# A change to a kernel

A Trainium2 kernel in raw Bass. Each change is traced through the code before it is run; then its result is given, and at the end why.

## The inputs

From the reference program:

~~~python
kernel_name = 'mk_adaln_attn_ffn_d2_seqx_r8_2f8465'
~~~

The reference program's inputs, by name, type and shape:

~~~text
x: float32 [16, 128, 128]
itok_B_0_7: int32 [16]
fside_Bx2_0: float32 [16, 2]
condB_angle: float32 [16]
condB_zX: float32 [16]
condB_zY: float32 [16]
condB_zR: float32 [16]
itok_B_0_2: int32 [16]
L0_cond_weight: float32 [8, 128, 128]
L0_cond_bias: float32 [8, 128]
L0_attn_W_key: float32 [16, 128, 64]
L0_attn_W_query: float32 [16, 128, 64]
L0_attn_W_values: float32 [16, 128, 64]
L0_attn_W_output: float32 [16, 64, 128]
L0_attn_Bias_key: float32 [16, 64]
L0_attn_Bias_query: float32 [16, 64]
L0_attn_Bias_values: float32 [16, 64]
L0_attn_Bias_output: float32 [128]
L0_ffn_Wqkv: float32 [6, 128, 3072]
L0_ffn_q_scale: float32 [6, 64]
L0_ffn_k_scale: float32 [6, 64]
L0_ffn_Wo: float32 [6, 1024, 128]
L0_ffn_ln_g: float32 [6, 128]
L0_ffn_ln_b: float32 [6, 128]
L0_ffn_W1: float32 [6, 128, 682]
L0_ffn_b1: float32 [6, 682]
L0_ffn_W2: float32 [6, 341, 128]
L0_ffn_b2: float32 [6, 128]
L1_attn_Wq: float32 [128, 128]
L1_attn_Wk: float32 [128, 128]
L1_attn_Wv: float32 [128, 256]
L1_attn_Wg: float32 [128, 256]
L1_attn_Wgk1: float32 [128, 16]
L1_attn_Wgk2: float32 [16, 128]
L1_attn_bgk2: float32 [128]
L1_attn_Wo: float32 [256, 128]
L1_attn_rms_w: float32 [64]
L1_cond2_expert_wi: float32 [4, 128, 512]
L1_cond2_expert_wo: float32 [4, 512, 128]
L1_cond2_share_wi: float32 [3, 128, 512]
L1_cond2_share_wo: float32 [3, 512, 128]
L1_cond2_gate_vecs: float32 [3, 4]
L1_cond2_gate_w1: float32 [512, 128]
L1_cond2_gate_w2: float32 [128, 4]
L1_ffn_Wg: float32 [128, 8]
L1_ffn_bg: float32 [8]
L1_ffn_W1: float32 [8, 128, 128]
L1_ffn_b1: float32 [8, 128]
L1_ffn_W2: float32 [8, 128, 128]
L1_ffn_b2: float32 [8, 128]
~~~

## The kernel

This version passes the check below. Parts that the changes do not touch are left out, as marked.

~~~python
from contextlib import ExitStack
import numpy as np
import concourse.bass as bass
from concourse import mybir
F32 = mybir.dt.float32
BF16 = mybir.dt.bfloat16
I32 = mybir.dt.int32
ALU = mybir.AluOpType
ACT = mybir.ActivationFunctionType
AX = mybir.AxisListType
B = 16
P = 128
N = B * P
HALF = P // 2
CH = 4
CW = CH * P
NCH = B // CH
HEADS, HD = 16, 64
GROUPS = 4
GH = HEADS // GROUPS
GV = GH * HD
TICKS = B * GROUPS
# ... lines 23 to 42 left out
GLH, GLK, GLV, RANK = 4, 32, 64, 16
GATE_NORM = 16.0
GLA_STEPS = 6 + 3 + 1 + 2 * CH
TYPES, F, FJ, NEXP = 3, 512, 4, 7
E_FREE, E_DOWN = 2, 10
ME = 8
D_PREP, D_QKV, D_NORM, D_ROPE, D_TURN, D_V, D_SCORE, D_EXP, D_REC, D_PROB, D_OUT, D_PROJ = 1, 2, 3, 4, 5, 6, 6, 7, 8, 9, 10, 11
R_CB, R_LNG, R_LNB, R_B2, R_MB1, R_GK, R_BO = 0, 8, 14, 20, 26, 34, 35
R_B1 = 36
ROWS = R_B1 + 6 * DEPTH
def runs(kind, u, delay):
    t = u - delay
# ... lines 55 to 61 stand in the diff
        for u in range(BODY):
# ... lines 63 to 68 stand in the diff
        self.x_loaded = sem("x_loaded")
        self.small_loaded = sem("small_loaded")
        self.rows_zeroed = sem("rows_zeroed")
        self.x_turned = sem("x_turned")
        self.x_state = sem("x_state")
        self.cond_turned = sem("cond_turned")
        self.cond_state = sem("cond_state")
        self.l0bias_loaded = sem("l0bias_loaded")
        self.consts_set = sem("consts_set")
        self.wqkv_loaded = sem("wqkv_loaded")
        self.wo_loaded = sem("wo_loaded")
# ... lines 80 to 83 left out
        self.wffn_loaded = sem("wffn_loaded")
# ... lines 85 to 113 left out
        self.lf_bias = sem("lf_bias")
        self.lf_h = sem("lf_h")
# ... lines 116 to 190 left out
class AttentionSemaphores:
    def __init__(self, sem):
# ... lines 193 to 198 left out
        self.normed = sem("attn_normed")
        self.roped_c = sem("attn_roped_c")
# ... lines 201 to 209 left out
        self.exp_ready = sem("attn_exp_ready")
        self.rec_ready = sem("attn_rec_ready")
# ... lines 212 to 215 left out
        self.p_scaled = sem("attn_p_scaled")
        self.oT_moved = sem("attn_oT_moved")
        self.y_ready = sem("attn_y_ready")
        self.added = sem("attn_added")
def build(nc, d, out):
    with ExitStack() as ctx:
# ... lines 222 to 225 left out
        bank = [ctx.enter_context(nc.psum_tensor(f"bank{i}", [P, 512], F32)) for i in range(6)]
# ... lines 227 to 241 left out
        ropec = sb("ropec", [P, 2, HD])
        ropes = sb("ropes", [P, 2, HD])
# ... lines 244 to 249 left out
        wv = sb("wv", [P, HEADS * HD])
        wo = sb("wo", [P, HEADS * HD // P, P])
# ... lines 252 to 257 left out
        bv = sb("bv", [P, HEADS * HD])
        qkscale = sb("qkscale", [P, DEPTH, 2, HD])
        tabc = sb("tabc", [P, 2, HD])
        tabs = sb("tabs", [P, 2, HD])
# ... lines 262 to 268 left out
        qn = [qn_pair[:, i, :] for i in range(2)]
        t1_pair = sb("t1_pair", [P, 2, 512])
        t1 = [t1_pair[:, i, :] for i in range(2)]
# ... lines 272 to 277 left out
        negmax = [sb(f"negmax{i}", [P, GH]) for i in range(2)]
        rowmax = [sb(f"rowmax{i}", [P, GH]) for i in range(2)]
        pr = [sb(f"pr{i}", [P, 512]) for i in range(2)]
        sums = [sb(f"sums{i}", [P, GH]) for i in range(2)]
        rec = [sb(f"rec{i}", [P, GH]) for i in range(2)]
        pT = [sb(f"pT{i}", [P, 512]) for i in range(2)]
        on = [sb(f"on{i}", [P, GV]) for i in range(2)]
        oT = [sb(f"oT{i}", [P, HEADS * HD]) for i in range(2)]
# ... lines 286 to 308 left out
        xc, xq, xn = t1, t2, qr
        xv, xr = ssc[0][:, 0:CH], ssc[1][:, 0:CH]
        gl = qn
# ... lines 312 to 314 left out
        mask_wide, pick_wide = t1[0][:, 0:P], oT[1][0:ME, 0:ME * P]
# ... lines 316 to 326 left out
        gsum, gep, gen_, gq1 = qn[0], qn[1], qr[0], qr[1]
# ... lines 328 to 348 left out
        e_h = t1
# ... lines 350 to 355 left out
        m_src, m_g, m_h = sq[0], t2, qn
# ... lines 357 to 364 left out
        def heads(ap):
            return ap.rearrange("p (h e) -> p h e", e=HD)
        def over(ap, shape, axis):
            return ap.unsqueeze(axis).to_broadcast(shape)
        @block.sync
        def _(sp):
# ... lines 371 to 392 left out
            for i, w in enumerate(("L0_attn_W_query", "L0_attn_W_key")):
                for g in range(GROUPS):
                    sp.dma_start(heads(wqk[:, g, i, :]), d[w][g * GH:(g + 1) * GH].rearrange("n e h -> e n h"))\
# ... lines 396 to 424 left out
            def load_attention(src_qkv):
                for i in range(2):
                    sp.dma_start(wqk[:, :, i, :], src_qkv[:, i * HEADS * HD:(i + 1) * HEADS * HD]
                                 .rearrange("e (g n) -> e g n", g=GROUPS)).then_inc(s.wqkv_loaded, 16)
                sp.dma_start(wv[:, :], src_qkv[:, 2 * HEADS * HD:3 * HEADS * HD]).then_inc(s.wqkv_loaded, 16)
            def load_wo(src):
                sp.dma_start(wo[:, :, :], src.rearrange("(c p) e -> p c e", p=P)).then_inc(s.wo_loaded, 16)
            def load_ffn(up, dn):
                sp.dma_start(w1[:, :], up).then_inc(s.wffn_loaded, 16)
                sp.dma_start(w2[:, 0:2, :], dn[0:2 * P, :].rearrange("(j p) e -> p j e", p=P))\
                    .then_inc(s.wffn_loaded, 16)
                sp.dma_start(w2[0:FCH[2][1], 2, :], dn[2 * P:INNER, :]).then_inc(s.wffn_loaded, 16)
            load_ffn(d["L0_ffn_W1"][0], d["L0_ffn_W2"][0])
            sp.wait_ge(a.v_ready, TICKS)
# ... lines 439 to 461 left out
            with sp.Fori(1, DEPTH) as l:
                def of_layer(name):
                    return d[name][bass.ds(l, 1)].rearrange("l e n -> (l e) n")
                sp.wait_ge(a.v_ready, (l + 1) * TICKS)
# ... lines 466 to 479 left out
        def starts(kind, u):
            t = u - D_PREP
            return t // GROUPS if runs(kind, u, D_PREP) and t % GROUPS == 0 else None
        def ends(kind, u):
            t = u - D_PROJ
            return t // GROUPS if runs(kind, u, D_PROJ) and t % GROUPS == GROUPS - 1 else None
        def pe_tick(pe, local):
            src = xs if local else ys
            def tick(kind, u, n, q, i):
                t = u - D_PROB
                if runs(kind, u, D_PROB):
                    pe.wait_ge(a.p_scaled, n + t + 1)
                    if reused(kind, t, 1):
                        pe.wait_ge(a.pT_moved, n + t)
                    for h in range(GH):
# ... lines 495 to 497 left out
                if b is not None:
                    pe.wait_ge(a.oT_moved, n + u - D_PROJ + 1)
                    if runs(kind, u - 1, D_V):
# ... lines 501 to 506 left out
                if runs(kind, u, D_TURN):
                    pe.wait_ge(a.qr_ready, n + t + 1)
                    if reused(kind, t, 1):
# ... lines 510 to 514 left out
                if runs(kind, u, D_V):
                    g = t % GROUPS
                    if reused(kind, t, 1):
                        pe.wait_ge(a.v_moved, n + t)
                    if ends(kind, u) is not None:
                        pe.wait_ge(a.added, q + ends(kind, u) + 1)
# ... lines 521 to 523 left out
                if b is not None and not local:
                    pe.wait_ge(s.wsel_ready, q + b + 1)
                    if runs(kind, u, D_EXP):
                        pe.wait_ge(a.exp_ready, n + u - D_EXP + 1)
# ... lines 528 to 530 left out
                if runs(kind, u, D_SCORE):
                    pe.wait_ge(a.qkT_moved, n + t + 1)
                    if reused(kind, t, 1):
                        pe.wait_ge(a.exp_ready, n + t)
                    if b is not None and not local:
                        pe.wait_ge(s.ys_ready, q + b + 1)
                    st = qkT[t % 2]
                    if local:
                        for r in range(2):
                            pe.matmul(sc_ps[:, r, :].rearrange("p (a k) -> p a k", a=2), ident16[:, :],
                                      over(local_mask[:, :], [P, 2, P], 1), start=True, stop=False,
                                      skip_group_check=True)
                    for pair in range(2):
                        for r in range(2):
                            mm = pe.matmul(sc_ps[:, r, pair * P:(pair + 1) * P],
                                           st[r * HD:(r + 1) * HD, pair * P:(pair + 1) * P],
                                           st[r * HD:(r + 1) * HD, (2 + pair) * P:(3 + pair) * P],
                                           start=not local, stop=True, skip_group_check=True)
                    mm.then_inc(a.sc_ready, 1)
                t = u - D_QKV
                if runs(kind, u, D_QKV):
                    g = t % GROUPS
                    if g == 0:
                        if local:
# ... lines 555 to 557 left out
                    if reused(kind, t, 2):
                        pe.wait_ge(a.normed if local else a.qr_ready, n + t - 1)
# ... lines 560 to 562 left out
                t = u - D_PROB
                if runs(kind, u, D_PROB):
                    pe.wait_ge(a.pT_moved, n + t + 1)
                    pe.wait_ge(a.v_moved, n + t + 1)
                    if reused(kind, t, 1):
                        pe.wait_ge(a.oT_moved, n + t)
                    for h in range(GH):
                        at, row, col = (h % 2 * 2 + h // 2) * P, h % 2 * HD, h // 2 * P
                        mm = pe.matmul(oT_ps[row:row + HD, col:col + P], vt[t % GROUPS][:, h * HD:(h + 1) * HD],
                                       pT[t % 2][:, at:at + P], start=True, stop=True)
                    mm.then_inc(a.o_ready, 1)
# ... lines 574 to 585 stand in the diff
                    dve.wait_ge(a.roped_s, n + t + 1)
                    if reused(kind, t, 2):
# ... lines 588 to 593 stand in the diff
                        dve.wait_ge(a.rs_ready, n + t + 1)
                        if reused(kind, t, 2):
                            dve.wait_ge(a.roped_s, n + t - 1)
                        dve.tensor_tensor(heads(qn[t % 2][:, :]), heads(qk_ps[t % 2][:, :]),
                                          over(rs[t % 2][:, :], [P, 8, HD], 2), ALU.mult).then_inc(a.normed, 1)
                    else:
                        dve.wait_ge(a.qk_ready, n + t + 1)
                        if reused(kind, t, 2):
                            dve.wait_ge(a.qkT_ready, n + t - 1)
                        dve.tensor_tensor(qr[t % 2][:, :], qk_ps[t % 2][:, :],
                                          bqk[:, t % GROUPS, :, :].rearrange("p i n -> p (i n)"),
                                          ALU.add).then_inc(a.qr_ready, 1)
                t = u - D_NORM
                if runs(kind, u, D_NORM) and local:
                    dve.wait_ge(a.squared, n + t + 1)
                    dve.tensor_reduce(ss[t % 2][:, :], heads(sq[t % 2][:, :]), AX.X, ALU.add).then_inc(a.summed, 1)
                    if reused(kind, t, 2):
                        dve.wait_ge(a.rs_ready, n + t - 1)
# ... lines 612 to 617 stand in the diff
                    at = bass.ds((2 * i + b) * P, P)
                    if local:
                        dve.tensor_tensor(ZT[:, at], y_ps, ZT[:, at], ALU.add).then_inc(a.added, 1)
                    else:
                        dve.scalar_tensor_tensor(XT[:, at], y_ps, cols[:, R_BO:R_BO + 1], XT[:, at],
                                                 ALU.add, ALU.add).then_inc(a.added, 1)
                t = u - D_V
                if runs(kind, u, D_V) and not local:
                    dve.wait_ge(a.v_ready, n + t + 1)
                    if reused(kind, t, GROUPS):
                        dve.wait_ge(a.o_ready, n + t - GROUPS + 1)
# ... lines 629 to 631 left out
                if runs(kind, u, D_SCORE):
# ... lines 633 to 636 left out
                    if reused(kind, t, 2):
                        dve.wait_ge(a.exp_ready, n + t - 1)
                    if local:
                        dve.tensor_reduce(by_head[0], sc, AX.X, ALU.max, negate=True).then_inc(a.negmax_ready, 1)
                    else:
                        on_all = lambda m: m[:, :].unsqueeze(1).unsqueeze(1).to_broadcast([P, 2, 2, P])
                        dve.tensor_tensor(sc, sc, on_all(keep), ALU.mult).then_inc(a.kept, 1)
                        dve.wait_ge(a.kept, n + t + 1)
                        dve.tensor_tensor(sc, sc, on_all(fill), ALU.add).then_inc(a.filled, 1)
                        dve.wait_ge(a.filled, n + t + 1)
                        dve.tensor_reduce(by_head[1], sc, AX.X, ALU.max).then_inc(a.maxed, 1)
# ... lines 648 to 659 stand in the diff
                t = u - D_EXP
                if runs(kind, u, D_EXP):
                    act.wait_ge(a.negmax_ready, n + t + 1)
                    if reused(kind, t, 4):
                        act.wait_ge(a.pT_ready, n + t - 3)
                    if reused(kind, t, 2):
                        act.wait_ge(a.rec_ready, n + t - 1)
                    for h in range(GH):
                        ex = act.activation(pr[t % 4][:, h * P:(h + 1) * P], sc_ps[:, h // 2, h % 2 * P:(h % 2 + 1) * P],
                                            ACT.Exp, bias=negmax[t % 2][:, h:h + 1],
                                            scale=1.0 if local else HD ** -0.5, accum_out=sums[t % 2][:, h:h + 1])
                    ex.then_inc(a.exp_ready, 1)
                b = starts(kind, u)
                if b is not None and not local:
# ... lines 674 to 679 left out
                if runs(kind, u, D_NORM) and local:
                    act.wait_ge(a.qk_ready, n + t + 1)
                    if reused(kind, t, 2):
# ... lines 683 to 685 left out
                if runs(kind, u, D_PROB):
                    act.wait_ge(a.pT_ready, n + t + 1)
                    if reused(kind, t, 2):
# ... lines 689 to 691 left out
                if runs(kind, u, D_V) and local:
                    act.wait_ge(a.v_ready, n + t + 1)
                    if reused(kind, t, GROUPS):
# ... lines 695 to 697 left out
                if runs(kind, u, D_OUT):
                    act.wait_ge(a.o_ready, n + t + 1)
                    if t % GROUPS == 0 and reused(kind, t, 2 * GROUPS):
# ... lines 701 to 704 left out
                if runs(kind, u, D_TURN):
                    act.wait_ge(a.qkT_ready, n + t + 1)
                    if reused(kind, t, 2):
# ... lines 708 to 710 left out
                if b is not None and local:
# ... lines 712 to 716 left out
            return tick
        def pool_tick(pool, local, l=None):
            def tick(kind, u, n, q, i):
                b = starts(kind, u)
                if b is not None and not local:
                    if kind != "first" or b >= 2:
                        pool.wait_ge(s.ys_ready, q + b - 1)
                    who = pool.value_load(subject[0:1, bass.ds(2 * i + b, 1)], min_val=0, max_val=SUBJ - 1)
                    pool.tensor_copy(wsel[:, b % 2, :], condT[:, bass.ds(who, 1), :]).then_inc(s.wsel_ready, 1)
                t = u - D_REC
                if runs(kind, u, D_REC):
                    pool.wait_ge(a.rec_ready, n + t + 1)
                    p = pr[t % 4][:, :].rearrange("p (h k) -> p h k", h=GH)
                    pool.tensor_tensor(p, p, over(rec[t % 2][:, :], [P, GH, P], 2), ALU.mult).then_inc(a.p_scaled, 1)
                t = u - D_ROPE
                if runs(kind, u, D_ROPE) and local:
                    if kind == "first" and t == 0:
                        pool.wait_ge(s.tables_ready, l * 3 + 3)
                    pool.wait_ge(a.normed, n + t + 1)
                    if reused(kind, t, 2):
                        pool.wait_ge(a.qr_ready, n + t - 1)
                    pool.tensor_tensor(t2[t % 2][:, :].rearrange("p (i h f e) -> p i h f e", i=2, h=GH, f=2),
                                       qn[t % 2][:, :].rearrange("p (i h f e) -> p i h f e", i=2, h=GH, f=2)
                                       [:, :, :, ::-1, :],
                                       over(tabs[:, :, :].rearrange("p i (f e) -> p i f e", f=2),
                                            [P, 2, GH, 2, HD // 2], 2), ALU.mult).then_inc(a.roped_s, 1)
                t = u - D_NORM
                if runs(kind, u, D_NORM) and local:
                    pool.wait_ge(a.clamped, n + t + 1)
                    if reused(kind, t, 2):
                        pool.wait_ge(a.normed, n + t - 1)
                    pool.tensor_tensor(rs[t % 2][:, :], ssc[t % 2][:, :], neg_half[:, 0:8], ALU.pow)\
                        .then_inc(a.rs_ready, 1)
            return tick
        def images(eng, tick):
            def chunks_of(b):
                with eng.Fori(1, RG_BODIES) as i:
                    for u in range(RG_BODY):
                        tick("steady", u, b * RG_BODIES + i, b)
            for u in range(RG_BODY):
                tick("first", u, 0, 0)
            chunks_of(0)
            with eng.Fori(1, B) as b:
                for u in range(RG_BODY):
                    tick("turn", u, b * RG_BODIES, b)
                chunks_of(b)
            for u in range(RG_PROD):
                tick("last", u, B * RG_BODIES, B)
        def in_turn(kind, u, delay):
            return kind in ("steady", "turn") or runs(kind, u, delay)
        def by_row(ap):
            return ap.rearrange("p (r w) -> p r w", r=RG_ROWS)
        def y_arguments(eng, kind, u, n):
            if kind != "first":
                eng.wait_ge(s.rg_hat, n + u - RG_BODY + 1)
            done = s.rg_yarg_first if u == 0 else s.rg_yarg
            eng.tensor_tensor(by_row(rg_uy[u]), over(minus_index[:, :], [P, RG_ROWS, P], 1),
                              over(rg_yrow[:, bass.ds((n + u) * RG_ROWS, RG_ROWS)], [P, RG_ROWS, P], 2), ALU.add)\
                .then_inc(done, 1)
        def pe_image(pe):
            def tick(kind, u, m, b):
# ... lines 778 to 788 left out
            return tick
        def dve_image(dve):
            def tick(kind, u, m, b):
# ... lines 792 to 810 left out
            return tick
        def act_image(act):
            def tick(kind, u, m, b):
# ... lines 814 to 829 left out
            return tick
        def pool_image(pool):
            def tick(kind, u, m, b):
                n = m * RG_BODY
                if kind != "last":
# ... lines 835 to 838 left out
                    pool.tensor_tensor(by_row(rg_ux[u]), over(rg_xcol[:, bass.ds(b * P, P)], [P, RG_ROWS, P], 1),
                                       over(rg_xrow[:, bass.ds((n + u) * RG_ROWS, RG_ROWS)], [P, RG_ROWS, P], 2),
                                       ALU.add).then_inc(s.rg_xarg, 1)
            return tick
        def shift_in(act, c, l):
            act.wait_ge(a.added, l * B + B + CH * (c + 1))
            lo = ZT[0:HALF, c * CW:(c + 1) * CW]
            hi = ZT[HALF:P, c * CW:(c + 1) * CW].rearrange("p (b t) -> p b t", b=CH)
            if c >= 2:
                act.wait_ge(s.lf_centred, l * NCH + c - 1)
            act.copy(xf[c % 2][0:HALF, :], lo).then_inc(s.lf_shifted, 1)
# ... lines 850 to 856 stand in the diff
                    pe.wait_ge(s.lf_centred, l * NCH + c)
                pe.matmul(qk_ps[0][:, :], mean_w[:, :], xf[c % 2][:, :], start=True, stop=True)\
                    .then_inc(s.lf_mean, 1)
            def var(c):
                pe.wait_ge(s.lf_squared, l * NCH + c + 1)
                if c >= 1:
                    pe.wait_ge(s.lf_normed, l * NCH + c)
                for j in range(CH):
                    mm = pe.matmul(qk_ps[1][:, j:j + 1], xq[c % 2][:, j * P:(j + 1) * P], mean_w[:, 0:1],
                                   start=True, stop=True)
                mm.then_inc(s.lf_var, 1)
            def spread(c):
                pe.wait_ge(s.lf_rstd, l * NCH + c + 1)
                for j in range(CH):
                    mm = pe.transpose(qk_ps[1][:, j * P:(j + 1) * P], xr[:, j:j + 1].to_broadcast([P, P]), ident[:, :])
                mm.then_inc(s.lf_spread, 1)
            def hidden(c, j):
                k = 3 * c + j
                o, w = FCH[j]
                if j == 0:
                    pe.wait_ge(s.lf_xn, l * NCH + c + 1)
                if k >= 2:
                    pe.wait_ge(s.lf_gated, l * 12 + k - 1)
                pe.matmul(bank[2 + k % 2][0:w, :], w1[:, o:o + w], xn[c % 2][:, :], start=True, stop=True)
                pe.matmul(bank[4 + k % 2][0:w, :], w1[:, INNER + o:INNER + o + w], xn[c % 2][:, :],
                          start=True, stop=True).then_inc(s.lf_h, 1)
            def down(c):
                if c >= 1:
                    pe.wait_ge(s.lf_state, l * NCH + c)
                for j, (o, w) in enumerate(FCH):
# ... lines 887 to 906 stand in the diff
                if c >= 2:
                    dve.wait_ge(s.lf_squared, l * NCH + c - 1)
                    dve.wait_ge(s.lf_normed, l * NCH + c - 1)
                dve.tensor_tensor(xc[c % 2][:, :], xf[c % 2][:, :], qk_ps[0][:, :], ALU.subtract)\
                    .then_inc(s.lf_centred, 1)
            def vareps(c):
                dve.wait_ge(s.lf_var, l * NCH + c + 1)
                if c >= 1:
                    dve.wait_ge(s.lf_rstd, l * NCH + c)
                dve.tensor_scalar(xv, qk_ps[1][:, 0:CH], LN_EPS, None, ALU.add).then_inc(s.lf_vareps, 1)
            def norm(c):
                dve.wait_ge(s.lf_spread, l * NCH + c + 1)
                dve.wait_ge(s.lf_centred, l * NCH + c + 1)
                dve.tensor_tensor(xc[c % 2][:, :], xc[c % 2][:, :], qk_ps[1][:, :], ALU.mult).then_inc(s.lf_normed, 1)
                dve.wait_ge(s.lf_normed, l * NCH + c + 1)
                if c >= 2:
                    dve.wait_ge(s.lf_h, l * 12 + 3 * (c - 1))
                dve.tensor_scalar(xn[c % 2][:, :], xc[c % 2][:, :], cols[:, bass.ds(l + R_LNG, 1)],
                                  cols[:, bass.ds(l + R_LNB, 1)], ALU.mult, ALU.add).then_inc(s.lf_xn, 1)
            def gate(c, j):
                k = 3 * c + j
                w = FCH[j][1]
                dve.wait_ge(s.lf_gelu, l * 12 + k + 1)
                if c >= 2 and j == 0:
                    dve.wait_ge(s.lf_y, l * NCH + c - 1)
                dve.scalar_tensor_tensor(hg[c % 2][j][0:w, :], bank[2 + k % 2][0:w, :],
                                         cols[0:w, bass.ds(l + R_B1 + DEPTH * j, 1)], gl[k % 2][0:w, :],
                                         ALU.add, ALU.mult).then_inc(s.lf_gated, 1)
            def state(c):
# ... lines 936 to 955 stand in the diff
                if c >= 2:
                    act.wait_ge(s.lf_var, l * NCH + c - 1)
                act.activation(xq[c % 2][:, :], xc[c % 2][:, :], ACT.Square).then_inc(s.lf_squared, 1)
            def gelu(c, j):
                k = 3 * c + j
                w = FCH[j][1]
                act.wait_ge(s.lf_h, l * 12 + k + 1)
                if k >= 2:
# ... lines 964 to 986 stand in the diff
            return ap.rearrange("p (b t) -> p b t", b=CH)
        def gla_pe(pe, c):
            at = bass.ds(c * CW, CW)
            pe.matmul(bank[0][:, :], lap[:, :], XT[:, at], start=True, stop=True).then_inc(s.g_lapx, 1)
            pe.wait_ge(s.g_src, c + 1)
            pe.matmul(bank[1][:, :], gwq[:, :], gsrc[:, :], start=True, stop=True).then_inc(s.g_qk, 1)
            pe.matmul(bank[2][:, :], gwk[:, :], gsrc[:, :], start=True, stop=True).then_inc(s.g_qk, 1)
            pe.matmul(bank[3][0:RANK, :], gwl1[:, :], gsrc[:, :], start=True, stop=True).then_inc(s.g_low, 1)
            pe.wait_ge(s.g_low_moved, c + 1)
            pe.matmul(bank[0][:, :], gwl2[:, :], glow[:, :], start=True, stop=True).then_inc(s.g_decay, 1)
            def products(j):
# ... lines 998 to 1043 left out
        def gla_dve(dve, c):
            at = bass.ds(c * CW, CW)
            seqs = bass.ds(c * CH, CH)
# ... lines 1047 to 1052 left out
            ge, gn, gl_, gy = xf[0], xf[1], t1[0], t1[1]
# ... lines 1054 to 1060 left out
            ordered(dve.tensor_tensor(seqs_of(gy[:, :]), seqs_of(x), over(diffuse[:, 2, seqs], [P, CH, P], 2), ALU.mult))
            ordered(dve.tensor_tensor(gy[:, :], gy[:, :], gn[:, :], ALU.mult))
            ordered(dve.tensor_tensor(seqs_of(ge[:, :]), seqs_of(ge[:, :]), over(diffuse[:, 1, seqs], [P, CH, P], 2),
                                      ALU.mult))
            dve.wait_ge(s.g_lapx, c + 1)
            ordered(dve.tensor_tensor(seqs_of(gl_[:, :]), seqs_of(bank[0][:, :]), over(diffuse[:, 0, seqs], [P, CH, P], 2),
# ... lines 1067 to 1094 left out
            def masked(j):
# ... lines 1096 to 1099 left out
                dve.tensor_tensor(ga[j % 2][:, :].rearrange("p (h c t) -> p h c t", h=GLH, c=2),
                                  scores[:, j % 2, :].rearrange("p (c h t) -> p h c t", h=GLH, c=2),
                                  over(gmask[:, :].rearrange("p (c t) -> p c t", c=2), [P, GLH, 2, HALF], 1),
# ... lines 1103 to 1105 left out
            for j in range(CH):
# ... lines 1107 to 1115 left out
                dve.tensor_tensor(by_head(gon[j % 2]), by_head(g_o_ps[j % 2][:, 0:GLH * GLV]),
                                  over(grs[j % 2][:, :], [P, GLH, GLV], 2), ALU.mult).then_inc(s.g_o_read, 1)
# ... lines 1118 to 1121 left out
                dve.tensor_tensor(by_head(gout[j % 2][:, :]), by_head(gon[j % 2]),
                                  over(rmsw[:, :], [P, GLH, GLV], 1), ALU.mult).then_inc(s.g_gated, 1)
# ... lines 1124 to 1126 left out
        def gla_act(act, c):
            ge, gn, gl_ = xf[0], xf[1], t1[0]
# ... lines 1129 to 1197 left out
        def gate_dve(dve):
# ... lines 1199 to 1209 left out
            ordered(dve.tensor_tensor(tw, tw, over(typem[:, :], [P, TYPES, 4], 2), ALU.subtract))
# ... lines 1211 to 1214 left out
            ordered(dve.reciprocal(typem[:, :], typem[:, :]))
            ordered(dve.tensor_tensor(tw, tw, over(typem[:, :], [P, TYPES, 4], 2), ALU.mult))
# ... lines 1217 to 1220 left out
            for i in range(2):
                ordered(dve.tensor_tensor(pick[:, 0:B * TYPES].rearrange("p (b t) -> p b t", b=B), is_type[:, :, :],
                                          over(typew[:, i:i + 11:5], [P, B, TYPES], 1), ALU.mult))
# ... lines 1224 to 1246 left out
            ordered(dve.reciprocal(gate_max[:, :], gate_max[:, :]))
            ordered(dve.tensor_scalar(gate_p[:, :], gate_p[:, :], gate_max[:, :], None, ALU.mult))
            dve.tensor_tensor(gate_diag[:, :].rearrange("p (b k) -> p b k", b=B), over(gate_p[:, :], [B, B, 4], 1),
                              over(ident[0:B, 0:B], [B, B, 4], 2), ALU.mult).then_inc(s.e_gate_diag, 1)
# ... lines 1251 to 1260 left out
        def experts_pe(pe, i):
# ... lines 1262 to 1272 left out
            def down(u, x):
                job = i * 10 + u * 5 + x
                parity = (u * 5 + x) % 2
                pe.wait_ge(s.e_relu, job + 1 + E_FREE)
                if x == 0:
                    pe.wait_ge(s.e_moved, i * 2 + u - 1 + E_FREE)
                w = e_sel[u][:, (2 + x) * F:(3 + x) * F].rearrange("p (j e) -> p j e", j=FJ) if x < 2 else down_of(2 + x)
                for j in range(FJ):
                    mm = pe.matmul(bank[2 + u][:, 0:P], w[:, j, :], e_h[parity][:, j * P:(j + 1) * P],
                                   start=(x == 0 and j == 0), stop=(x == 4 and j == FJ - 1))
                mm.then_inc(s.e_down, 1)
            jobs = [(u, x) for u in range(2) for x in range(5)]
            up(*jobs[0])
            for n, job in enumerate(jobs):
                if n + 1 < len(jobs):
                    up(*jobs[n + 1])
                down(*job)
        def experts_relu(eng, i, mine):
            for u in range(2):
                for x in range(5):
# ... lines 1293 to 1295 left out
                    eng.wait_ge(s.e_up, job + 1)
                    eng.wait_ge(s.e_relu, job + E_FREE)
                    eng.wait_ge(s.e_down, job - 1 + E_DOWN)
                    if x <= 1:
                        eng.wait_ge(s.e_scaled, i * 2 + u + 1)
                    if mine:
                        eng.tensor_scalar(e_h[parity][:, :], bank[parity][:, :], e_scale[u][:, x:x + 1], 0.0,
                                          ALU.mult, ALU.max).then_inc(s.e_relu, 1)
                    else:
                        eng.activation(e_h[parity][:, :], bank[parity][:, :], ACT.Relu,
                                       scale=e_scale[u][:, x:x + 1]).then_inc(s.e_relu, 1)
                if mine:
                    eng.wait_ge(s.e_down, i * 10 + u * 5 + 5 + E_DOWN)
                    eng.tensor_copy(ZT[:, bass.ds((i * 2 + u) * P, P)], bank[2 + u][:, 0:P]).then_inc(s.e_moved, 1)
# ... lines 1310 to 1346 left out
        def moe_dve(dve, c):
# ... lines 1348 to 1356 left out
            ordered(dve.tensor_tensor(by_seq(m_logits[:, :]), by_seq(bank[0][:, 0:CH * ME]),
                                      over(m_gate_b[:, :], [P, CH, ME], 1), ALU.add))
            ordered(dve.tensor_reduce(m_max[:, :], by_seq(m_logits[:, :]), AX.X, ALU.max))
            dve.tensor_tensor(by_seq(m_logits[:, :]), by_seq(m_logits[:, :]), over(m_max[:, :], [P, CH, ME], 2),
                              ALU.is_equal).then_inc(s.m_equal, 1)
            dve.wait_ge(s.m_equal, c + 1)
            ordered(dve.tensor_tensor(by_seq(m_logits[:, :]), by_seq(m_logits[:, :]), over(m_rank[:, :], [P, CH, ME], 1),
# ... lines 1364 to 1366 left out
            dve.tensor_tensor(by_seq(m_hot[:, :]), by_seq(m_logits[:, :]), over(m_max[:, :], [P, CH, ME], 2),
# ... lines 1368 to 1385 left out
        def _(pe):
# ... lines 1387 to 1400 left out
            pe.wait_ge(s.cond_state, 4)
            pe.wait_ge(s.x_state, NCH)
            pe.wait_ge(s.wqkv_loaded, 16 * 9)
            pe.wait_ge(s.wo_loaded, 16)
            attention_pass(pe, pe_tick(pe, False), 0, 0)
            pe.wait_ge(a.added, B)
            pe.wait_ge(s.rg_consts, 1)
            pe.wait_ge(a.qkT_moved, TICKS)
            images(pe, pe_image(pe))
            pe.wait_ge(s.rg_summed, B * RG_CHUNKS)
            pe.wait_ge(s.rg_consts, 9)
# ... lines 1412 to 1419 stand in the diff
            with pe.Fori(0, NCH) as c:
                gla_pe(pe, c)
            gate_pe(pe)
            pe.sem_inc(s.e_down, E_DOWN)
            with pe.Fori(0, B // 2) as i:
                experts_pe(pe, i)
            pe.wait_ge(s.m_loaded, 16 * 6)
            with pe.Fori(0, NCH) as c:
                moe_pe(pe, c)
            pe.wait_ge(s.m_added, NCH)
            for c in range(NCH):
# ... lines 1431 to 1437 left out
        def _(dve):
# ... lines 1439 to 1462 left out
            attention_pass(dve, dve_tick(dve, False), 0, 0)
# ... lines 1464 to 1491 left out
            dve.wait_ge(s.rg_tables, B + 1)
            images(dve, dve_image(dve))
            for of_local in (a.summed, a.clamped, a.normed, a.roped_c):
                dve.sem_inc(of_local, TICKS)
            with dve.Fori(0, DEPTH) as l:
                if_scale = qkscale[:, bass.ds(l, 1), :, :].rearrange("p l i e -> p (l i) e")
                dve.tensor_tensor(tabc[:, :, :], ropec[:, :, :], if_scale, ALU.mult).then_inc(s.tables_ready, 1)
                for f in range(2):
                    mine, other = slice(f * HD // 2, (f + 1) * HD // 2), slice((1 - f) * HD // 2, (2 - f) * HD // 2)
                    dve.tensor_tensor(tabs[:, :, mine], ropes[:, :, mine], if_scale[:, :, other], ALU.mult)\
                        .then_inc(s.tables_ready, 1)
# ... lines 1503 to 1510 stand in the diff
                dve.tensor_tensor(XT[:, at], XT[:, at], ZT[:, at], ALU.add).then_inc(s.x_final, 1)
            dve.wait_ge(s.x_final, NCH)
            dve.wait_ge(s.g_loaded, 16 * 15)
            with dve.Fori(0, NCH) as c:
                gla_dve(dve, c)
            gate_dve(dve)
            dve.wait_ge(s.e_scales, 1)
            dve.sem_inc(s.e_relu, E_FREE)
            dve.sem_inc(s.e_moved, E_FREE)
            with dve.Fori(0, B // 2) as i:
                experts_scale(dve, i)
# ... lines 1522 to 1524 left out
            with dve.Fori(0, NCH) as c:
                moe_dve(dve, c)
            dve.wait_ge(s.m_added, NCH)
            for c in range(NCH):
                dve.wait_ge(s.out_turned, c + 1)
                dve.tensor_copy(ZT[:, c * CW:(c + 1) * CW], qk_ps[c % 2][:, :]).then_inc(s.out_ready, 1)
        @block.scalar
        def _(act):
            attention_pass(act, act_tick(act, False), 0, 0)
            act.wait_ge(s.rg_tables, 1)
            act.activation(wave[:, :, :], phase[:, :, :], ACT.Sin).then_inc(s.rg_wave, 1)
            images(act, act_image(act))
# ... lines 1537 to 1544 stand in the diff
            gate_act(act)
            with act.Fori(0, B // 2) as i:
                experts_relu(act, i, 0)
            with act.Fori(0, NCH) as c:
                moe_act(act, c)
        @block.gpsimd
        def _(pool):
            pool.memset(neg_half[:, :], -0.5).then_inc(s.consts_set, 1)
            pool.wait_ge(s.ids_loaded, 16)
            pool.wait_ge(s.cond_state, 4)
            attention_pass(pool, pool_tick(pool, False), 0, 0)
            pool.wait_ge(s.rg_tables, B + 1)
            images(pool, pool_image(pool))
# ... lines 1558 to 1565 stand in the diff
            with pool.Fori(0, B // 2) as i:
                experts_pool(pool, i)
def constants():
    f = np.float32
    tok = np.arange(P)
    half = np.arange(0, HD, 2, dtype=np.float64)
    freqs = tok[:, None] / 10000.0 ** (half / HD)[None, :]
    scale = ((half + 0.4 * HD) / (1.4 * HD))[None, :] ** ((tok - P // 2) / (WINDOW // 2))[:, None]
    two = lambda t: np.concatenate([t, t], 1)
    qk = np.stack([8.0 * two(scale), 1.0 / two(scale)], 1)
    sign = np.where(np.arange(HD) < HD // 2, -1.0, 1.0)
    lag = tok[:, None] - tok[None, :]
# ... lines 1578 to 1580 left out
    return {
# ... lines 1582 to 1590 left out
        "c_fill": np.where(lag < 0, f(FILL) * f(HD ** 0.5), 0).astype(f),
# ... lines 1592 to 1611 left out
~~~

## The check

Each version is built for the chip and then run in the instruction-level simulator with its race detector on. The run must end, and the outputs must be finite and agree with the reference within bounds. A version can fail by a data race, a semaphore race, a deadlock, NaN or inf, wrong values, a read of memory that it has not written, or a refusal by the build. The simulator fills memory that was never written with NaN and refuses most reads of bytes that still belong to an earlier tile. The race detector takes semaphore waits and drains, with what follows from them, as order. Queue order serves between TensorE's matmuls and transposes, except in the row-tile case below; on another engine it does not order a compute instruction's write after an earlier compute instruction's read, whatever the distance. It also counts as data races, when nothing orders them, two engines on one PSUM bank and 32-partition quadrant, reads included; two matmuls from different row tiles of one tiling mode into one bank and quadrant; and two Pool instructions in which different Q7 cores both read or both write the same 16 partitions, the cores being counted from each operand's start partition. A wait on an engine's compute instruction covers its earlier compute instructions. Most reads of SBUF or PSUM bytes last written under another tensor's name are refused, padding included.

## Change 1, to the kernel above

~~~diff
--- before.py
+++ after.py
@@ -55,7 +55,7 @@
     return kind == "steady" or (kind == "first" and t >= 0) or (kind == "last" and t < 0)
 def reused(kind, t, back):
     return kind != "first" or t >= back
-def attention_pass(eng, tick, ticks, seqs):
+def attention_pass(eng, tick, ticks, seqs, ahead=None):
     for u in range(2 * BODY):
         tick("first", u, ticks, seqs, 0)
     with eng.Fori(2, TICKS // BODY) as i:
@@ -63,6 +63,8 @@
             tick("steady", u, ticks + i * BODY, seqs + i * 2, i)
     for u in range(D_PROJ):
         tick("last", u, ticks + TICKS, seqs + B, TICKS // BODY)
+        if ahead:
+            ahead(u)
 class Semaphores:
     def __init__(self, sem):
         self.const_loaded = sem("const_loaded")
@@ -574,12 +576,6 @@
             return tick
         def dve_tick(dve, local):
             def tick(kind, u, n, q, i):
-                t = u - D_REC
-                if runs(kind, u, D_REC):
-                    dve.wait_ge(a.exp_ready, n + t + 1)
-                    if reused(kind, t, 2):
-                        dve.wait_ge(a.p_scaled, n + t - 1)
-                    dve.reciprocal(rec[t % 2][:, :], sums[t % 2][:, :]).then_inc(a.rec_ready, 1)
                 t = u - D_TURN
                 if runs(kind, u, D_TURN) and local:
                     dve.wait_ge(a.roped_c, n + t + 1)
@@ -588,6 +584,12 @@
                         dve.wait_ge(a.qkT_ready, n + t - 1)
                     dve.tensor_tensor(qr[t % 2][:, :], t1[t % 2][:, :], t2[t % 2][:, :], ALU.add)\
                         .then_inc(a.qr_ready, 1)
+                t = u - D_REC
+                if runs(kind, u, D_REC):
+                    dve.wait_ge(a.exp_ready, n + t + 1)
+                    if reused(kind, t, 2):
+                        dve.wait_ge(a.p_scaled, n + t - 1)
+                    dve.reciprocal(rec[t % 2][:, :], sums[t % 2][:, :]).then_inc(a.rec_ready, 1)
                 t = u - D_ROPE
                 if runs(kind, u, D_ROPE):
                     if local:
@@ -612,6 +614,12 @@
                     dve.wait_ge(a.summed, n + t + 1)
                     dve.tensor_scalar(ssc[t % 2][:, :], ss[t % 2][:, :], L2_EPS, None, ALU.max)\
                         .then_inc(a.clamped, 1)
+                t = u - D_ROPE
+                if runs(kind, u, D_ROPE) and local:
+                    dve.wait_ge(a.normed, n + t + 1)
+                    dve.tensor_tensor(t1[t % 2][:, :].rearrange("p (i h e) -> p i h e", i=2, h=GH),
+                                      qn[t % 2][:, :].rearrange("p (i h e) -> p i h e", i=2, h=GH),
+                                      over(tabc[:, :, :], [P, 2, GH, HD], 2), ALU.mult).then_inc(a.roped_c, 1)
                 b = ends(kind, u)
                 if b is not None:
                     dve.wait_ge(a.y_ready, q + b + 1)
@@ -648,12 +656,6 @@
                         dve.wait_ge(a.maxed, n + t + 1)
                         dve.tensor_scalar(negmax[t % 2][:, :], rowmax[t % 2][:, :], -HD ** -0.5, None, ALU.mult)\
                             .then_inc(a.negmax_ready, 1)
-                t = u - D_ROPE
-                if runs(kind, u, D_ROPE) and local:
-                    dve.wait_ge(a.normed, n + t + 1)
-                    dve.tensor_tensor(t1[t % 2][:, :].rearrange("p (i h e) -> p i h e", i=2, h=GH),
-                                      qn[t % 2][:, :].rearrange("p (i h e) -> p i h e", i=2, h=GH),
-                                      over(tabc[:, :, :], [P, 2, GH, HD], 2), ALU.mult).then_inc(a.roped_c, 1)
             return tick
         def act_tick(act, local):
             def tick(kind, u, n, q, i):
@@ -850,7 +852,6 @@
             act.copy(xf[c % 2][HALF:P, :].rearrange("p (b t) -> p b t", b=CH)[:, :, 1:P], hi[:, :, 0:P - 1])\
                 .then_inc(s.lf_shifted, 1)
         def ffn_pe(pe, l):
-            pe.wait_ge(s.wffn_loaded, l * 48 + 48)
             def mean(c):
                 pe.wait_ge(s.lf_shifted, l * (2 * NCH) + 2 * (c + 1))
                 if c >= 1:
@@ -887,20 +888,27 @@
                     pe.wait_ge(s.lf_gated, l * 12 + 3 * c + j + 1)
                     mm = pe.matmul(scores[:, 0, :], w2[0:w, j, :], hg[c % 2][j][0:w, :], start=(j == 0), stop=(j == 2))
                 mm.then_inc(s.lf_y, 1)
-            mean(0)
-            var(0)
-            spread(0)
-            for c in range(NCH):
-                if c + 1 < NCH:
-                    mean(c + 1)
-                hidden(c, 0)
-                hidden(c, 1)
-                if c + 1 < NCH:
-                    var(c + 1)
-                hidden(c, 2)
-                if c + 1 < NCH:
-                    spread(c + 1)
-                down(c)
+            def ahead(u):
+                if u == 5:
+                    mean(0)
+                if u == 7:
+                    var(0)
+                if u == 8:
+                    spread(0)
+            def rest():
+                pe.wait_ge(s.wffn_loaded, l * 48 + 48)
+                for c in range(NCH):
+                    if c + 1 < NCH:
+                        mean(c + 1)
+                    hidden(c, 0)
+                    hidden(c, 1)
+                    if c + 1 < NCH:
+                        var(c + 1)
+                    hidden(c, 2)
+                    if c + 1 < NCH:
+                        spread(c + 1)
+                    down(c)
+            return ahead, rest
         def ffn_dve(dve, l):
             def centre(c):
                 dve.wait_ge(s.lf_mean, l * NCH + c + 1)
@@ -936,20 +944,26 @@
                 dve.wait_ge(s.lf_y, l * NCH + c + 1)
                 dve.scalar_tensor_tensor(ZT[:, c * CW:(c + 1) * CW], scores[:, 0, :], cols[:, bass.ds(l + R_B2, 1)],
                                          ZT[:, c * CW:(c + 1) * CW], ALU.add, ALU.add).then_inc(s.lf_state, 1)
-            centre(0)
-            vareps(0)
-            norm(0)
-            for c in range(NCH):
-                if c + 1 < NCH:
-                    centre(c + 1)
-                gate(c, 0)
-                gate(c, 1)
-                if c + 1 < NCH:
-                    vareps(c + 1)
-                gate(c, 2)
-                if c + 1 < NCH:
-                    norm(c + 1)
-                state(c)
+            def ahead(u):
+                if u == 5:
+                    centre(0)
+                if u == 7:
+                    vareps(0)
+                if u == 8:
+                    norm(0)
+            def rest():
+                for c in range(NCH):
+                    if c + 1 < NCH:
+                        centre(c + 1)
+                    gate(c, 0)
+                    gate(c, 1)
+                    if c + 1 < NCH:
+                        vareps(c + 1)
+                    gate(c, 2)
+                    if c + 1 < NCH:
+                        norm(c + 1)
+                    state(c)
+            return ahead, rest
         def ffn_act(act, l):
             def square(c):
                 act.wait_ge(s.lf_centred, l * NCH + c + 1)
@@ -964,23 +978,35 @@
                     act.wait_ge(s.lf_gated, l * 12 + k - 1)
                 act.activation(gl[k % 2][0:w, :], bank[4 + k % 2][0:w, :], ACT.Gelu,
                                bias=gate_b[0:w, j:j + 1]).then_inc(s.lf_gelu, 1)
-            shift_in(act, 0, l)
-            square(0)
-            act.wait_ge(s.lf_bias, l + 1)
-            for c in range(NCH):
-                if c + 1 < NCH:
-                    shift_in(act, c + 1, l)
-                gelu(c, 0)
-                if c + 1 < NCH:
-                    square(c + 1)
-                gelu(c, 1)
-                gelu(c, 2)
+            def ahead(u):
+                if u == 4:
+                    shift_in(act, 0, l)
+                if u == 6:
+                    square(0)
+            def rest():
+                act.wait_ge(s.lf_bias, l + 1)
+                for c in range(NCH):
+                    if c + 1 < NCH:
+                        shift_in(act, c + 1, l)
+                    gelu(c, 0)
+                    if c + 1 < NCH:
+                        square(c + 1)
+                    gelu(c, 1)
+                    gelu(c, 2)
+            return ahead, rest
         def ffn_pool(pool, l):
-            for c in range(NCH):
+            def rstd(c):
                 pool.wait_ge(s.lf_vareps, l * NCH + c + 1)
                 if c >= 1:
                     pool.wait_ge(s.lf_spread, l * NCH + c)
                 pool.tensor_tensor(xr, xv, neg_half[:, 0:CH], ALU.pow).then_inc(s.lf_rstd, 1)
+            def ahead(u):
+                if u == 7:
+                    rstd(0)
+            def rest():
+                for c in range(1, NCH):
+                    rstd(c)
+            return ahead, rest
         def sections(ap):
             return ap.rearrange("p (b c t) -> p b c t", b=CH, c=2)
         def seqs_of(ap):
@@ -1412,8 +1438,9 @@
             with pe.Fori(0, DEPTH) as l:
                 pe.wait_ge(s.wqkv_loaded, l * 48 + 16 * 12)
                 pe.wait_ge(s.wo_loaded, l * 16 + 32)
-                attention_pass(pe, pe_tick(pe, True), (l + 1) * TICKS, (l + 1) * B)
-                ffn_pe(pe, l)
+                ahead, rest = ffn_pe(pe, l)
+                attention_pass(pe, pe_tick(pe, True), (l + 1) * TICKS, (l + 1) * B, ahead)
+                rest()
             pe.wait_ge(s.lf_state, DEPTH * NCH)
             pe.wait_ge(s.x_final, NCH)
             pe.wait_ge(s.g_loaded, 16 * 15)
@@ -1503,8 +1530,9 @@
                 dve.wait_ge(s.tables_ready, l * 3 + 3)
                 dve.tensor_copy(gate_b[:, :].unsqueeze(2), cols[:, R_B1 + 3 * DEPTH:ROWS]
                                 .rearrange("p (j l) -> p j l", l=DEPTH)[:, :, bass.ds(l, 1)]).then_inc(s.lf_bias, 1)
-                attention_pass(dve, dve_tick(dve, True), (l + 1) * TICKS, (l + 1) * B)
-                ffn_dve(dve, l)
+                ahead, rest = ffn_dve(dve, l)
+                attention_pass(dve, dve_tick(dve, True), (l + 1) * TICKS, (l + 1) * B, ahead)
+                rest()
             for c in range(NCH):
                 at = slice(c * CW, (c + 1) * CW)
                 dve.wait_ge(s.lf_state, (DEPTH - 1) * NCH + c + 1)
@@ -1537,8 +1565,9 @@
             act.wait_ge(s.rg_summed, B * RG_CHUNKS)
             act.sem_inc(a.squared, TICKS)
             with act.Fori(0, DEPTH) as l:
-                attention_pass(act, act_tick(act, True), (l + 1) * TICKS, (l + 1) * B)
-                ffn_act(act, l)
+                ahead, rest = ffn_act(act, l)
+                attention_pass(act, act_tick(act, True), (l + 1) * TICKS, (l + 1) * B, ahead)
+                rest()
                 act.wait_ge(s.lf_state, l * NCH + NCH)
             with act.Fori(0, NCH) as c:
                 gla_act(act, c)
@@ -1558,8 +1587,9 @@
             for of_local in (a.rs_ready, a.roped_s):
                 pool.sem_inc(of_local, TICKS)
             with pool.Fori(0, DEPTH) as l:
-                attention_pass(pool, pool_tick(pool, True, l), (l + 1) * TICKS, (l + 1) * B)
-                ffn_pool(pool, l)
+                ahead, rest = ffn_pool(pool, l)
+                attention_pass(pool, pool_tick(pool, True, l), (l + 1) * TICKS, (l + 1) * B, ahead)
+                rest()
             with pool.Fori(0, NCH) as c:
                 gla_pool(pool, c)
             pool.wait_ge(s.e_loaded, 16 * 9)
~~~

### Trace

1. Hunks in diff order.
 - `attention_pass` gains `ahead`, called after each "last" tick.
 - DVE tick: REC (`rec`, `sums`) moves below TURN (`qr`, `t1`, `t2`).
 - DVE tick: `roped_c` (`t1`, `qn`, `tabc`) moves from the tick's end to before the `ends` block.
 - `ffn_pe`: the `wffn_loaded` wait moves into `rest`; `mean(0)`, `var(0)`, `spread(0)` go to ticks 5, 7, 8 (`qk_ps[0]`, `qk_ps[1]`).
 - `ffn_dve`: `centre(0)`, `vareps(0)`, `norm(0)` go to ticks 5, 7, 8 (`t1[0]`, `ssc[0]`, `qr[0]`).
 - `ffn_act`: `shift_in(0)` and `square(0)` go to ticks 4 and 6 (`xf[0]`, `t2[0]`); `lf_bias` wait in `rest`.
 - `ffn_pool`: `rstd(0)` goes to tick 7 (`ssc[1]`).
 - The four engine bodies call `ahead` and `rest`.

2. Numbers. `seqs + i * 2` with four groups a sequence gives BODY = 8, and TICKS = 64. In "last", `u` runs 0 to 10 and a stage runs while `u < delay`: QKV to u=1, ROPE to 3, TURN to 4, SCORE to 5, EXP to 6, REC to 7, PROB to 8, OUT to 9. `ends` holds at t = -5 (u=6) and t = -1 (u=10).

3. The REC/TURN swap. Each block sets its own `t`, and ROPE sets it again after them. TURN needs `roped_c` and `roped_s` of the previous tick, and `qkT_ready` two ticks back. Pool's `roped_s` in tick u-1 follows Pool's REC, fed by DVE's REC of tick u-1. No wait points forward, so no cycle appears.

4. The moved `roped_c`. Does its write of `t1[t % 2]` still follow the `qr` add that read t-2? It waits on `a.normed, n + t + 1`, an increment DVE issues after TURN in this tick, and that wait covers earlier DVE instructions. Does `normed` overwrite `qn[t % 2]` before `roped_c` of t-2 has read it? TURN, ahead of it, executes `dve.wait_ge(a.roped_c, ...)` for the previous tick. Both orders hold.

5. `mean(0)` on PE after tick 5 writes all of `qk_ps[0]`, last used at t=62. TURN in PE tick 4 waits `a.qr_ready` for t=63; that add follows `roped_c`, which waited on `normed`, which follows `rs_ready` and `squared`. Both readers have finished. The same chain frees `qk_ps[1]` for `var(0)`.

6. `centre(0)` writes `t1[0]`, read by the DVE add of t=62. It waits `lf_mean`, from PE after PE saw `qr_ready` of t=63, so the read is ordered. `square(0)` writes `t2[0]`, read by the same add; its `lf_centred` wait covers it. `norm(0)` writes `qr[0]`, read by PE transposes of t=62; its `lf_spread` wait covers them.

7. `vareps(0)` writes `ssc[0]`; Pool's read for t=62 raised `rs_ready`, which DVE waited on. `rstd(0)` writes `ssc[1]`, read by Pool at t=63; it waits `lf_vareps`, downstream of `normed` for t=63 and hence of `rs_ready`. Ordered. `xf` and the lengthened `pr` list are defined in omitted lines, so any alias between them cannot be judged.

8. Deadlock. The chain is ACT 4, PE 5, DVE 5, ACT 6, PE 7, DVE 7, Pool 7, PE 8, DVE 8. PE tick 7 needs `p_scaled` of t=62 (Pool tick 6). DVE tick 7 needs `exp_ready` of t=63 (ACT tick 6), whose `negmax_ready` comes from DVE tick 5. Nothing returns to a later point.

9. What did the old placement order implicitly? Formerly `centre(0)` through `norm(0)` followed every attention tick on DVE, so `lf_xn` implied the last `added`. Now `lf_xn` for c=0 is raised after DVE tick 8. DVE still reads `y_ps` in tick 10: `dve.tensor_tensor(ZT[:, at], y_ps, ZT[:, at], ALU.add).then_inc(a.added, 1)`.

10. PE after tick 10 runs `rest`: `wffn_loaded`, `mean(1)`, `hidden(0, 0)`, `hidden(0, 1)`. `mean(1)` waits `lf_shifted` at l*8+4 and `lf_centred` at l*4+1. ACT's `shift_in(1)` waits `added` at (l+1)*16+8, not +16. `hidden(0, *)` adds only `lf_xn` at l*4+1; its `lf_gated` wait needs k >= 2. `var(1)` would be ordered after DVE tick 10, through `lf_squared` and `centre(1)`, but it stands after both hidden calls. Thus nothing makes these two calls wait for the DVE read of the last sequence's y.

11. Do they touch the same bank? k=0 writes `bank[2]` and `bank[4]`; k=1 writes `bank[3]` and `bank[5]`. The definition of `y_ps` is omitted, but the six banks and the two-bank scores fill PSUM's eight banks. `mean(c+1)` fills a whole bank while `bank[2..5]` and `scores` are live, so `qk_ps` must be `bank[0]` and `bank[1]`.

12. Could y sit outside banks 2 to 5? In `qk_ps`, y would lie in a bank that DVE's `normed` reads whole. In the scores, the printed SCORE waits contain none on `added`. The PE's visible attention wait on `added` is in D_V: `pe.wait_ge(a.added, q + ends(kind, u) + 1)`, which marks y as sharing v's bank. That bank is among 2 to 5, and D_V no longer runs at u=10.

13. So PE's write in `hidden(0, 0)` or `hidden(0, 1)` and DVE's read of `y_ps` share a bank and its quadrants with no order. The Trainium skill's PSUM page makes two engines on one bank and quadrant a collision even for disjoint bytes. PE may also overwrite y before it is read.

14. Other last reads in those banks: PE waits `pT_moved`, `v_moved` and `oT_moved` for t=63 and `qkT_moved` before SCORE, so only y is exposed.

15. Weighing: the early chain itself is ordered, and no hang is seen. The lost edge from the last `added` to the first hidden matmuls exists in every layer, and a detector that follows waits should report it. The forecast is a data race on y's PSUM bank; the remaining doubt is the omitted bank assignment.

Verdict before the run: it fails with a data race (chance of passing: 7 in 100).

### Result

The version failed with a data race.

~~~text
PsumBankConflict: PSUM bank conflict (core 0): DVE READ(bank4) and the earlier PE WRITE(bank4) both use PSUM bank 4, partitions 0-31, and nothing orders them: the earlier instruction is PE instruction #4789 and engine DVE is only synchronized with PE instructions through #4786.
Prior Instruction I-2218 :  PE Matmult out=[dt.float32@bank4_set:[[512, 128], [1, 512]]] in=[dt.float32@qr_pair_set:[[1024, 128], [1, 512]], dt.float32@w1_set+341:[[682, 128], [1, 128]]] start_tensor_calc=True stop_tensor_calc=True tile_size=(128, 128) tile_position=(0, 0)  update:S[lf_h]++1
Current Instruction I-4340 : DVE TensorTensor wait:S[attn_y_ready]>=R[DVE_tmp_4337] out=[dt.float32@ZT_set+1920:[[2048, 128], [1, 128]]] in=[dt.float32@bank4_set+256:[[512, 128], [1, 128]], dt.float32@ZT_set+1920:[[2048, 128], [1, 128]]] op=AluOpType.add  update:S[attn_added]++1
~~~

## Trying a fix

Step 13 holds. PE #4789 (I-2218), with `w1_set+341` and `qr_pair_set`, is the second matmul of `hidden(0, 0)`. I-4340, with `bank4_set+256` and `ZT_set+1920` (sequence 15), is the DVE add. DVE knows PE only through #4786. The repair needs the final `added` before `hidden(0, 0)`.

~~~diff
--- before.py
+++ after.py
@@ -877,4 +877,6 @@
                 if j == 0:
                     pe.wait_ge(s.lf_xn, l * NCH + c + 1)
+                    if c == 0:
+                        pe.wait_ge(a.added, (l + 2) * B)
                 if k >= 2:
                     pe.wait_ge(s.lf_gated, l * 12 + k - 1)
~~~

`added` stands at `(l + 1) * B` before layer l's pass and gains 16 in it, so the wait covers the last y read; `hidden(0, 1)` follows in PE's queue. DVE raises that count in tick 10 from PE's earlier projection, so no cycle arises. The next layer's increments follow the counted ones. The early chain stays. What remains is a hidden alias of `xf` or `hg` in left-out lines, though layer 0's early chain ran without complaint. Chance of passing: 90 in 100.

The patched version passed the check.

The pass confirms the added wait in the simulator; the patched version was not run on a chip. It cures the fault: the first `hidden` matmuls now follow the last y add. The early `mean`, `var` and `spread` stay, and `mean(1)` is not held by the new wait; only the overlap of `hidden(0, *)` with that add is given up. No other printed place needs the same mend.

## Why change 1 failed

The Trainium skill's PSUM page and the check give the rule: two engines on one bank and quadrant must be ordered, even at different columns. Before the change `norm(0)` stood after DVE's whole attention pass, so `lf_xn` carried that order. A chip would be exposed (not run): a collision error if the two overlap, and the 512-column write can destroy y before it is read.

The trace in hindsight. The forecast of the trace was right, with the right cause. Steps 9, 10 and 13 decided it.

Step 2 is incomplete where it says "`ends` holds at t = -5 (u=6) and t = -1 (u=10)". At u = 2, t = -9 and -9 % 4 = 3, so it holds there too. The verdict does not depend on it.

Steps 11 and 12 inferred the place of `y_ps` from omitted definitions. The message settles the bank, and with it that `hidden(0, 0)` is the call named. Whether v shares that bank stays unprinted. Step 7 left a possible alias between `xf` and `pr` open; the patched version keeps the early chain and passed the check, so no unordered alias was met there.

To carry over. When the start of a following phase is pulled into the drain of the previous one, list the PSUM reads and writes still to come after each moved instruction, and check that another engine's later access to the same banks and quadrants is ordered after them, by its own wait or through a chain of waits. A semaphore that is now raised before them no longer gives that order.
